# A change to a kernel

A Trainium2 kernel in raw Bass. Each change is traced through the code before it is run; then its result is given, and at the end why.

## The inputs

From the reference program:

~~~python
kernel_name = 'mk_macaron_d1_jaxref_r8_1c05da'
_drawn_inputs = setup_inputs
def setup_inputs(seed: int=0):
    np.random.seed(seed)
    _w = jnp.asarray
    def _L0_attn_setup():
        import jax, jax.numpy as jnp
        import numpy as np
        LR = 0.001
        def _mlp(params, h):
            W1, b1, W2, b2 = params
            return jax.nn.silu(h @ W1 + b1) @ W2 + b2
        key = jax.random.key(seed)
        ks = jax.random.split(key, 6)
        B, S, D = (8, 256, 128)
        sc = 1.0 / np.sqrt(D)
        x = jax.random.normal(ks[0], (B, S, D), dtype=jnp.float32)
        W_Q = jax.random.normal(ks[1], (D, D), dtype=jnp.float32) * sc
        W_KV = jax.random.normal(ks[2], (D, 2 * D), dtype=jnp.float32) * sc
        W1 = jax.random.normal(ks[3], (D, D), dtype=jnp.float32) * sc
        b1 = jnp.zeros((D,), dtype=jnp.float32)
        W2 = jax.random.normal(ks[4], (D, D), dtype=jnp.float32) * sc
        b2 = jnp.zeros((D,), dtype=jnp.float32)
        return {'x': x, 'W_Q': W_Q, 'W_KV': W_KV, 'W1': W1, 'b1': b1, 'W2': W2, 'b2': b2}
    _L0_attn_in = _L0_attn_setup()
    def _L0_ffn_setup():
        import jax, jax.numpy as jnp
        import numpy as np
        TOP_K = 2
        def _mlp(x, w_fc, w_proj):
            return jnp.square(jax.nn.relu(x @ w_fc.T)) @ w_proj.T
        key = jax.random.key(seed)
        ks = jax.random.split(key, 6)
        B, S, D, E = (4, 256, 128, 8)
        d_ff = 4 * D
        x = jax.random.normal(ks[0], (B, S, D), dtype=jnp.float32)
        router_w = jax.random.normal(ks[1], (E, D), dtype=jnp.float32) * 0.02
        w_fc = jax.random.normal(ks[2], (E, d_ff, D), dtype=jnp.float32) * 0.02
        w_proj = jax.random.normal(ks[3], (E, D, d_ff), dtype=jnp.float32) * 0.02
        shared_fc = jax.random.normal(ks[4], (d_ff, D), dtype=jnp.float32) * 0.02
        shared_proj = jax.random.normal(ks[5], (D, d_ff), dtype=jnp.float32) * 0.02
        return {'x': x, 'router_w': router_w, 'w_fc': w_fc, 'w_proj': w_proj, 'shared_fc': shared_fc, 'shared_proj': shared_proj}
    _L0_ffn_in = _L0_ffn_setup()
    _d = {'L0_attn_x': _L0_attn_in['x'], 'L0_attn_W_Q': _L0_attn_in['W_Q'], 'L0_attn_W_KV': _L0_attn_in['W_KV'], 'L0_attn_W1': _L0_attn_in['W1'], 'L0_attn_b1': _L0_attn_in['b1'], 'L0_attn_W2': _L0_attn_in['W2'], 'L0_attn_b2': _L0_attn_in['b2'], 'L0_ffn_router_w': _L0_ffn_in['router_w'], 'L0_ffn_w_fc': _L0_ffn_in['w_fc'], 'L0_ffn_w_proj': _L0_ffn_in['w_proj'], 'L0_ffn_shared_fc': _L0_ffn_in['shared_fc'], 'L0_ffn_shared_proj': _L0_ffn_in['shared_proj']}
    _x0 = _d['L0_attn_x']
    _d['L0_attn_x'] = jax.random.normal(jax.random.fold_in(jax.random.key(seed), 1), (2, 1024, 128), dtype=_x0.dtype)
    del _x0
    return _d
def setup_inputs(seed=0):
    import zlib
    import numpy as np
    out = dict(_drawn_inputs(seed))
    spreads = {'L0_attn_b1': (0.0, 0.1), 'L0_attn_b2': (0.0, 0.1)}
    factors = {'L0_attn_W_KV': 4.576,
     'L0_ffn_router_w': 3.979,
     'L0_ffn_w_fc': 3.785,
     'L0_ffn_w_proj': 3.454}
    for name, (base, spread) in spreads.items():
        noise = np.random.default_rng([zlib.crc32(name.encode()), seed]).standard_normal(out[name].shape)
        drawn = base * np.exp(spread * noise) if base else spread * noise
        out[name] = jnp.asarray(drawn.astype(out[name].dtype))
    for name, factor in factors.items():
        out[name] = (out[name] * factor).astype(out[name].dtype)
    return out
~~~

## The kernel

This version passes the check below. Parts that the changes do not touch are left out, as marked.

~~~python
from contextlib import ExitStack
from dataclasses import dataclass, field
from typing import Any
import concourse.bass as bass
from concourse import mybir
ALU = mybir.AluOpType
ACT = mybir.ActivationFunctionType
AX = mybir.AxisListType
F32 = mybir.dt.float32
F32R = mybir.dt.float32r
I32 = mybir.dt.int32
U32 = mybir.dt.uint32
P = 128
B = 2
S = 1024
T = B * S
STEPS = P // B
NBLK = T // P
# ... lines 19 to 22 left out
TOPK = 2
FJ = 4
F = FJ * P
# ... lines 26 to 29 left out
ROW = P + 2
# ... lines 31 to 36 left out
FIRST_AHEAD = 4
TOL = 3e-5
LR = 1e-3
GRAD = LR * 2.0 / (B * P)
EPS = 1e-5
@dataclass
class Chain:
    h_bank: Any
    y_bank: Any
    d_bank: Any
    t_bank: Any
# ... lines 48 to 53 stand in the diff
    ed: Any
    aa: Any
    ee: Any
    u: Any
    slope: Any
    w1: Any
    w2: Any
    w2t: Any
    b1: Any
    b1_half: Any
    b2: Any
    h_done: Any
    a_done: Any
    th_done: Any
    y_done: Any
    t_done: Any
    aa_mm: Any
    aa_done: Any
    rows_done: Any
    e_done: Any
    u_done: Any
    slope_done: Any
    da_done: Any
    ee_mm: Any
    ee_done: Any
    et_done: Any
    erows_done: Any
    d_done: Any
@dataclass
class Step:
    chain: Chain
    n: int
    m: int
    block: int
    to: int
    old: Any = None
    products: bool = True
    params: int = 0
def mk_macaron(nc, x, wq, wkv, w1, b1, w2, w2t, b2, router, experts, out):
    with ExitStack() as ctx:
        def sb(name, shape, dt=F32):
            return ctx.enter_context(nc.sbuf_tensor(name, shape, dt))
        def psum(name):
            return ctx.enter_context(nc.psum_tensor(name, [P, 512], F32))
        def sem(name):
            return ctx.enter_context(nc.semaphore(name))
        bank = [psum(f"bank{i}") for i in range(8)]
        res = sb("res", [P, NBLK, P])
        rows = sb("rows", [P, TOPK, NBLK, ROW])
        ln = rows[:, 0, :, 0:P]
# ... lines 104 to 112 left out
        w2t_sb = sb("w2t_sb", [P, P])
        b1_sb = sb("b1_sb", [P, 1])
        b2_sb = sb("b2_sb", [P, 1])
        ident = sb("ident", [P, P])
# ... lines 117 to 121 left out
        earlier = sb("earlier", [P, P])
# ... lines 123 to 140 left out
        both = sb("both", [P, NBLK, E])
# ... lines 142 to 154 left out
        k_r = rounded[:, 0, :]
        kk_r = rounded[:, 1, :].rearrange("p (b d) -> p b d", d=P)
# ... lines 157 to 160 left out
        hid_hi = sb("hid_hi", [P, 2, F], F32R)
        hid_lo = sb("hid_lo", [P, 2, F], F32R)
        y_low = sb("y_low", [P, 2, P])
        y_out = sb("y_out", [P, YBUFS, P])
        q_hid = [sq[:, 0, :], sq[:, 1, :], relu[:, 0, :], relu[:, 1, :]]
        unused = sb("unused", [P, 1])
        k_t, v_t = stage[:, 0:T], stage[:, T:2 * T]
        k_rows = stage[:, 2 * T:3 * T].rearrange("p (b d) -> p b d", d=P)
        kk = stage[:, 3 * T:4 * T].rearrange("p (b d) -> p b d", d=P)
        q_t = ln_t
        tiles = stage[:, 0:NT * ROW].rearrange("p (t c) -> p t c", c=ROW)
# ... lines 172 to 189 stand in the diff
        squares = y_out
        slots_dram = [nc.dram_tensor(f"slots_dram{f}", (NT * P, ROW), F32) for f in range(2)]
        y_dram = nc.dram_tensor("y_dram", (TOPK * T, P), F32)
        norms = sb("norms", [P, 4])
        nrm = sb("nrm", [1, 4])
        good = sb("good", [1, 2])
        n_good = sb("n_good", [1, 1])
        flag = sb("flag", [1, 1], I32)
        x_in = sem("x_in")
        weights_in = sem("weights_in")
        consts_made = sem("consts_made")
# ... lines 201 to 253 left out
        params_done = sem("params_done")
# ... lines 255 to 278 left out
        s_upd = sem("s_upd")
        s_params = sem("s_params")
        qh_done = sem("qh_done")
        qa_done = sem("qa_done")
        stored = sem("stored")
        def chain_sems(name):
            return {n: sem(f"{name}_{n}") for n in (
                "h_done", "a_done", "th_done", "y_done", "t_done", "aa_mm", "aa_done", "rows_done", "e_done",
                "u_done", "slope_done", "da_done", "ee_mm", "ee_done", "et_done", "erows_done", "d_done")}
        krow_now, slope = last_ee[:, 0, :], last_ee[:, 1, :]
# ... lines 289 to 298 stand in the diff
            at[0] += 1
            ins.then_inc(dve_step, 1)
            dve.wait_ge(dve_step, at[0])
        def silu_rest(dst, pre, bias, gate):
            return nc.vector.scalar_tensor_tensor(dst, pre, bias, gate, ALU.add, ALU.mult)
        def col(block):
            return bass.ds(block * P, P)
        def rsqrt(dve, at, n):
            X, Y, Z = rs_x[:, 0:n], rs_y[:, 0:n], rs_t[:, 0:n]
            dve_link(dve, nc.vector.tensor_scalar(Z.bitcast(I32), X.bitcast(I32), 1, None, ALU.logical_shift_right), at)
            dve_link(dve, nc.vector.tensor_scalar(Y.bitcast(I32), Z.bitcast(I32), -1.0, float(0x5F3759DF),
                                                  ALU.mult, ALU.add), at)
            for _ in range(3):
                dve_link(dve, nc.vector.tensor_tensor(Z, X, Y, ALU.mult), at)
                dve_link(dve, nc.vector.scalar_tensor_tensor(Z, Z, -0.5, Y, ALU.mult, ALU.mult), at)
                dve_link(dve, nc.vector.scalar_tensor_tensor(Y, Z, 1.5, Y, ALU.add, ALU.mult), at)
# ... lines 315 to 326 left out
        def normalise(dve, at):
            dve.wait_ge(dve_step, at[0])
            dve_link(dve, nc.vector.tensor_scalar(rs_x[:, 0:NBLK], mv[:, :, 1], EPS, None, ALU.add), at)
            rsqrt(dve, at, NBLK)
            for b in range(NBLK):
                nc.vector.tensor_scalar(ln[:, b, :], res[:, b, :], mv[:, b, 0:1], rs_y[:, b:b + 1],
                                        ALU.subtract, ALU.mult).then_inc(ln_done, 1)
        def route(dve, at, f):
# ... lines 335 to 339 left out
            nc.vector.tensor_tensor(logits[:], logits[:], stat1[:].unsqueeze(2).to_broadcast(n3),
                                    ALU.subtract).then_inc(shifted_done, 1)
            dve.wait_ge(exp_done, f + 1)
            dve_link(dve, nc.vector.tensor_reduce(stat1[:], probs[:], AX.X, ALU.add), at)
            dve_link(dve, nc.vector.reciprocal(stat2[:], stat1[:]), at)
            dve_link(dve, nc.vector.tensor_tensor(probs[:], probs[:], stat2[:].unsqueeze(2).to_broadcast(n3),
                                                  ALU.mult), at)
# ... lines 347 to 357 left out
            nc.vector.tensor_tensor(both[:], chosen[:, 0], chosen[:, 1], ALU.add).then_inc(both_done, 1)
            dve_link(dve, nc.vector.tensor_tensor(stat1[:], top[:, :, 0], top[:, :, 1], ALU.add), at)
            dve_link(dve, nc.vector.tensor_scalar(stat1[:], stat1[:], 1e-9, None, ALU.max), at)
            dve_link(dve, nc.vector.reciprocal(stat2[:], stat1[:]), at)
            for k in range(TOPK):
                nc.vector.scalar_tensor_tensor(rows[:, k, :, P + 1], top[:, :, k], 0.5, stat2[:], ALU.mult, ALU.mult)
# ... lines 364 to 366 left out
            dve_link(dve, nc.vector.tensor_tensor_scan(upto[:].rearrange("p e b -> p (e b)"),
                                                       restart[:].rearrange("p e b -> p (e b)"), in_block, 0.0,
                                                       ALU.mult, ALU.add), at)
            dve_link(dve, nc.vector.tensor_tensor(place[:], upto[:, :, NBLK - 1:NBLK].to_broadcast(eb), fill_steps[:],
                                                  ALU.is_gt), at)
            dve_link(dve, nc.vector.tensor_reduce(n_tiles[:], place[:], AX.X, ALU.add), at)
            dve_link(dve, nc.vector.tensor_tensor_scan(end_tile[:], ones[:, 0:E], n_tiles[:], 0.0, ALU.mult,
                                                       ALU.add), at)
            flat = upto[:].rearrange("p e b -> p (e b)")
            dve_link(dve, nc.vector.tensor_tensor(flat, flat, in_block, ALU.subtract), at)
            dve_link(dve, nc.vector.tensor_tensor(flat, flat, before, ALU.add), at)
            dve_link(dve, nc.vector.tensor_tensor(n_tiles[:], end_tile[:], n_tiles[:], ALU.subtract), at)
            dve_link(dve, nc.vector.scalar_tensor_tensor(place[:], n_tiles[:].unsqueeze(2).to_broadcast(eb), float(P),
                                                         upto[:], ALU.mult, ALU.add), at)
            for k in range(TOPK):
                last = nc.vector.tensor_tensor(where[:, k], chosen[:, k], place[:].rearrange("p e b -> p b e"),
                                               ALU.mult)
            dve_link(dve, last, at)
            dve_link(dve, nc.vector.tensor_reduce(slot_f[:], where[:].rearrange("p k b e -> p (k b) e"), AX.X,
                                                  ALU.add), at)
# ... lines 387 to 391 left out
            dve_link(dve, nc.vector.tensor_reduce(expert_f[:].rearrange("p w t -> p (w t)"), passed_e[:], AX.X,
                                                  ALU.add), at)
            dve_link(dve, nc.vector.tensor_tensor(expert_f[:], expert_f[:], digit[:], ALU.mult), at)
            dve_link(dve, nc.vector.tensor_reduce(word_f[:], expert_f[:], AX.X, ALU.add), at)
            nc.vector.tensor_copy(words[:], word_f[:]).then_inc(words_done, 1)
        def add_out_rows(dve, g):
            dve.wait_ge(out_rows_done, g + 1)
            r = res[:].rearrange("p b d -> p (b d)")[:, g * COLS:(g + 1) * COLS]
            return nc.vector.tensor_tensor(r, r, bank[5][:], ALU.add).then_inc(res_done, 1)
        def tiles_of_buf(n):
            return (NT - n + YBUFS - 1) // YBUFS
        def load_params(eng, done):
            for dst, src in ((w1_sb, w1), (w2_sb, w2), (w2t_sb, w2t), (b1_sb, b1.rearrange("(p a) -> p a", a=1)),
                             (b2_sb, b2.rearrange("(p a) -> p a", a=1))):
                eng.dma_start(dst[:], src).then_inc(done, 16)
        def pe_ln_columns(pe, r, g):
# ... lines 408 to 413 left out
            for b in range(GRP):
                last = nc.tensor.transpose(bank[g % 2][:, b * P:(b + 1) * P], ln[:, g * GRP + b, :], ident[:])
# ... lines 416 to 504 left out
        def act_ffn(act, f):
# ... lines 506 to 512 left out
            for g in range(NG):
                act_ln_columns(act, 2 * f, g)
                nc.scalar.copy(lnT_hi[:, g * COLS:(g + 1) * COLS], bank[g % 2][:]).then_inc(lnT_hi_done, 1)
            for g in range(NG):
                nc.scalar.copy(rows[:, 1, g * GRP:(g + 1) * GRP, 0:P], ln[:, g * GRP:(g + 1) * GRP, :])\
# ... lines 518 to 523 left out
        def act_ln_columns(act, r, g):
            act.wait_ge(lnT_done, r * NG + g + 1)
            nc.scalar.copy(ln_t[:, g * COLS:(g + 1) * COLS], bank[g % 2][:]).then_inc(lnT_copied, 1)
        def act_tiles(act, f):
            n0 = f * NTILES
            def transposed(q):
# ... lines 530 to 533 left out
                nc.scalar.copy(tileT_hi[:, q % 2, 0:n], bank[6 + q % 2][:, 0:n]).then_inc(tileT_hi_done, 1)
# ... lines 535 to 539 left out
            def high(i):
# ... lines 541 to 543 left out
                nc.scalar.copy(hid_hi[:, i % 2, :], bank[2 + i % 2][:]).then_inc(hi_done, 1)
            def low_half(i):
# ... lines 546 to 548 left out
                nc.scalar.mul(y_low[:, i % 2, :], bank[4 + i % 2][:, P:2 * P],
# ... lines 550 to 559 left out
        def pe_keys(pe):
            for g in range(NG + 2):
                if g < NG:
                    pe_ln_columns(pe, 1, g)
                if 1 <= g <= NG:
# ... lines 565 to 567 left out
                    for done, w, out_bank in ((kcol_done, wkv_sb[:, 0:P], 2), (vcol_done, wkv_sb[:, P:2 * P], 3),
                                              (qcol_done, wq_sb[:], 4)):
                        if u:
                            pe.wait_ge(done, u)
                        nc.tensor.matmul(bank[out_bank][:], w, ln_t[:, cols], start=True,
                                         stop=True).then_inc(kv_mm_done, 1)
                if g >= 2:
# ... lines 575 to 578 left out
                    for b in range(GRP):
                        last = nc.tensor.transpose(bank[5][:, b * P:(b + 1) * P], k_t[:, col(u * GRP + b)], ident[:])
# ... lines 581 to 583 left out
                    for b in range(GRP):
                        last = nc.tensor.matmul(bank[7][:, b * P:(b + 1) * P], k_t[:, col(u * GRP + b)],
                                                k_t[:, col(u * GRP + b)], start=True, stop=True)
                    last.then_inc(kk_mm_done, 1)
        def act_keys(act):
            for g in range(NG + 2):
                if g < NG:
                    act_ln_columns(act, 1, g)
                if 1 <= g <= NG:
                    u = g - 1
                    act.wait_ge(kv_mm_done, 3 * u + 1)
                    nc.scalar.copy(k_t[:, u * COLS:(u + 1) * COLS], bank[2][:]).then_inc(kcol_done, 1)
                if g >= 2:
                    u = g - 2
                    act.wait_ge(kT_done, u + 1)
                    nc.scalar.copy(k_rows[:, u * GRP:(u + 1) * GRP, :].rearrange("p b d -> p (b d)"),
                                   bank[5][:]).then_inc(krows_copied, 1)
        def dve_keys(dve):
            for u in range(NG + 1):
# ... lines 603 to 608 left out
                if u:
                    dve.wait_ge(kk_mm_done, u)
                    nc.vector.scalar_tensor_tensor(
                        kk[:, (u - 1) * GRP:u * GRP, :], bank[7][:].rearrange("p (b d) -> p b d", d=P), 1.0,
                        kmask[:].rearrange("p b t -> p (b t)").unsqueeze(1).to_broadcast([P, GRP, P]), ALU.add, ALU.mult).then_inc(kk_done, 1)
        START_PARAMS = ("b1_half", "ahead_w1", "ahead_b1_half", "ahead_b1", "ahead_w2", "ahead_b2", "ahead_w2t")
        PARAMS = ("w1", "b1_half", "b1", "ahead_w1", "ahead_b1_half", "ahead_b1", "w2", "b2", "ahead_w2", "ahead_b2",
                  "w2t", "ahead_w2t")
        AHEAD_PARAMS = tuple(name for name in PARAMS if name.startswith("ahead"))
# ... lines 618 to 623 left out
        def first_steps():
            steps = []
            for i in range(FIRST_AHEAD):
                to = 2 if i == FIRST_AHEAD - 1 else i % 2
                steps.append(Step(ahead, i, i, 0, to, steps[-1] if steps else None))
            return steps
        def turn_steps(turn):
            n = FIRST_AHEAD + AHEAD * turn
            earlier = Step(ahead, n - 1, n - 1, turn, 2)
            late, early = [], []
            for r in range(ROUNDS):
                late.append(Step(final, ROUNDS * turn + r, (ROUNDS - 1) * turn + r, turn, r,
# ... lines 636 to 641 stand in the diff
            x, old = step.chain, step.old
            k_now = x.k[:, col(step.block)]
            if step.m:
                pe.wait_ge(x.aa_done, step.m)
            if old is None or old.chain is not x:
                if x is final:
                    pe.wait_ge(old.chain.d_done, old.n + 1)
                    mm(x.h_bank, as_kind(step, old.chain.ed[:, old.to, 1, :]), x.kk[:, step.block, :], stop=False)
                if x is ahead or turn:
                    pe.wait_ge(params_done, params_at(turn, "ahead_w1" if x is ahead else "w1"))
                mm(x.h_bank, x.w1, k_now, start=x is ahead).then_inc(x.h_done, 1)
            else:
                mm(x.h_bank, x.w1, k_now, stop=False)
                pe.wait_ge(x.d_done, old.n + 1)
                mm(x.h_bank, x.ed[:, old.to, 1, :], x.kk[:, step.block, :], start=False).then_inc(x.h_done, 1)
        def pe_y(pe, step, turn):
            x, old = step.chain, step.old
            fresh = old is None or old.chain is not x
            if step.m:
                pe.wait_ge(x.ee_done, step.m)
            if old is not None:
                pe.wait_ge(old.chain.erows_done, old.n + 1)
                if fresh:
                    pe.wait_ge(old.chain.aa_done, old.m + 1)
                mm(x.y_bank, as_kind(step, old.chain.ed[:, old.to, 0, :]), as_kind(step, old.chain.aa[:, old.to, :]),
                   stop=False)
            pe.wait_ge(x.a_done, step.n + 1)
            if fresh and (x is ahead or turn):
                pe.wait_ge(params_done, params_at(turn, "ahead_w2" if x is ahead else "w2"))
# ... lines 671 to 685 stand in the diff
                mm(x.d_bank, as_kind(step, old.chain.ee[:, old.to, :]), x.rows[:, 0:P], stop=False)
            pe.wait_ge(x.e_done, step.n + 1)
# ... lines 688 to 704 stand in the diff
            pe.wait_ge(x.erows_done, step.n + 1)
            mm(x.t_bank, x.rows[:, 0:P], e_now)
            nc.tensor.matmul(x.t_bank[:, P:2 * P + 2], e_now, x.rows[:], start=True, stop=True).then_inc(done, 1)
        def act_silu(act, step, turn):
            x = step.chain
            act.wait_ge(x.h_done, step.n + 1)
            if step.old is None or step.old.chain is not x:
                if x is final and turn == 0:
                    act.wait_ge(params_done, params_at(-1, "b1_half"))
                else:
                    act.wait_ge(params_done, params_at(turn, "ahead_b1" if x is ahead else "b1"))
            nc.scalar.activation(x.a, x.h_bank[:, 0:P], ACT.Silu, bias=x.b1).then_inc(x.a_done, 1)
            nc.scalar.activation(x.th, x.h_bank[:, 0:P], ACT.Tanh, bias=x.b1_half, scale=0.5).then_inc(x.th_done, 1)
        def act_rows(act, step):
            x = step.chain
            act.wait_ge(x.t_done, step.n + 1)
            nc.scalar.copy(x.rows[:, 0:P], x.t_bank[:, 0:P]).then_inc(x.rows_done, 1)
        def act_erows(act, step, turn):
            x = step.chain
            act.wait_ge(x.et_done, step.n + 1)
            if x is final and turn:
                if step.to == ROUNDS - 2:
# ... lines 727 to 733 stand in the diff
            if step.old is None or step.old.chain is not x:
                if x is ahead or turn:
                    dve.wait_ge(params_done, params_at(turn, "ahead_b2" if x is ahead else "b2"))
# ... lines 737 to 747 stand in the diff
            dve.wait_ge(x.da_done, step.n + 1)
            dve.wait_ge(x.slope_done, step.n + 1)
            nc.vector.scalar_tensor_tensor(x.ed[:, step.to, 1, :], x.slope, 1.0, x.d_bank[:, 0:P], ALU.subtract,
                                           ALU.mult).then_inc(x.d_done, 1)
# ... lines 752 to 759 stand in the diff
            nc.gpsimd.tensor_tensor(x.slope, x.u, x.rows[:, 0:P].bitcast(F32), ALU.subtract).then_inc(x.slope_done, 1)
        QY_BANK = (4, 6, 7, 0)
        def mm(out_bank, lhs_t, rhs, start=True, stop=True):
            return nc.tensor.matmul(out_bank[:, 0:P], lhs_t, rhs, start=start, stop=stop)
        mask = nmask[:].rearrange("p b t -> p (b t)")
        W = 2 * FJ * P
        block = ctx.enter_context(nc.Block())
        @block.sync
        def _(sp):
            for b in range(B):
                sp.dma_start(res[b * STEPS:(b + 1) * STEPS, :, :],
# ... lines 771 to 804 left out
        @block.gpsimd
        def _(pool):
            nc.gpsimd.memset(ident[:], 0.0)
            nc.gpsimd.memset(nmask[:], -GRAD)
            nc.gpsimd.memset(kmask[:], 0.5 * GRAD)
            nc.gpsimd.memset(rowmask[:], 0.0)
            nc.gpsimd.memset(ahead_rows[:].bitcast(F32), 1.0)
            nc.gpsimd.memset(last_rows[:], 1.0)
# ... lines 813 to 825 left out
            for k in range(TOPK):
                nc.gpsimd.iota(rows[:, k, :, P].bitcast(I32), pattern=[[P, NBLK]], base=k * T, channel_multiplier=1)
# ... lines 828 to 831 left out
            nc.gpsimd.affine_select(out=ident[:], in_=ident[:], compare_op=ALU.not_equal, fill=1.0, base=0,
# ... lines 833 to 844 left out
            def split_weights(experts):
                for k in experts:
                    pool.wait_ge(w_hi_done, k + 1)
                    nc.gpsimd.tensor_tensor(w_lo[:, k].rearrange("p a n -> p (a n)"), stage[:, k * W:(k + 1) * W],
                                            w_hi[:, k].rearrange("p a n -> p (a n)").bitcast(F32),
                                            ALU.subtract).then_inc(w_lo_done, 1)
            def pool_tiles(f):
                if f == 0:
                    split_weights(range(5))
                for g in range(NG):
                    cols = slice(g * COLS, (g + 1) * COLS)
                    pool.wait_ge(lnT_hi_done, f * NG + g + 1)
                    nc.gpsimd.tensor_tensor(lnT_lo[:, cols], ln_t[:, cols], lnT_hi[:, cols].bitcast(F32),
                                            ALU.subtract).then_inc(lnT_lo_done, 1)
# ... lines 859 to 863 left out
                for b in range(NBLK):
                    for k in range(TOPK):
                        n = k * NBLK + b
                        nc.gpsimd.indirect_dma_start(slots_dram[f].ap(),
                                                     bass.IndirectOffsetOnAxis(slots[:, n:n + 1], 0),
                                                     rows[:, k, b, :], None, bounds_check=NT * P - 1,
# ... lines 870 to 879 left out
            for g in range(NG):
                pool.wait_ge(kcol_done, g + 1)
                nc.gpsimd.tensor_copy(k_r[:, g * COLS:(g + 1) * COLS], k_t[:, g * COLS:(g + 1) * COLS])\
                  .then_inc(kr_done, 1)
                pool.wait_ge(kk_done, g + 1)
                nc.gpsimd.tensor_copy(kk_r[:, g * GRP:(g + 1) * GRP, :], kk[:, g * GRP:(g + 1) * GRP, :])\
                  .then_inc(kkr_done, 1)
            new = last_ed[:, ROUNDS - 1]
            def square_gap(turn):
                pool.wait_ge(gap_made, turn)
                nc.gpsimd.tensor_tensor(gap_sq, gap, gap, ALU.mult).then_inc(gap_squared, 1)
            def add_gap(turn):
                pool.wait_ge(gap_squared, turn)
                pool.wait_ge(new_squared, 1)
                nc.gpsimd.tensor_tensor(squares[:, 2:4, :], squares[:, 2:4, :], gap_sq, ALU.add)\
                  .then_inc(gap_done, 1)
            def square_new(turn):
                nc.gpsimd.tensor_tensor(new_sq, new, new, ALU.mult).then_inc(new_squared, 1)
            def add_new(turn):
                pool.wait_ge(new_squared, turn + 1)
                nc.gpsimd.tensor_tensor(squares[:, 0:2, :], squares[:, 0:2, :], new_sq, ALU.add)\
                  .then_inc(gap_done, 1)
            for step in first_steps():
                pool_slope(pool, step)
            for turn in range(NBLK):
                late, early = turn_steps(turn)
                between = [square_gap, add_gap, square_new, add_new] if turn else []
# ... lines 907 to 920 stand in the diff
            act.wait_ge(consts_made, 2)
            for scratch in slots_dram:
                act.dma_start(scratch.ap().rearrange("(t p) c -> p t c", p=P),
                              pad[:].unsqueeze(1).to_broadcast([P, NT, ROW])).then_inc(filled, 16)
            act_ffn(act, 0)
            act_keys(act)
            act.wait_ge(params_in, 16 * 7)
            act.wait_ge(kcol_done, NG)
            nc.scalar.activation(unused[:], k_t[:, 0:1], ACT.Silu)
            for step in first_steps():
# ... lines 931 to 933 left out
            for turn in range(NBLK):
                late, early = turn_steps(turn)
                for r in range(ROUNDS):
                    act_silu(act, late[r], turn)
                    if early:
                        if r:
                            act_erows(act, early[r - 1], turn)
                        act_silu(act, early[r], turn)
                    act_rows(act, late[r])
                    if early:
                        act_rows(act, early[r])
                    act_erows(act, late[r], turn)
                if early:
                    act_erows(act, early[-1], turn)
            act.wait_ge(flag_done, 1)
            ok = act.value_load(flag[0:1, 0:1], min_val=0, max_val=1)
            with act.If(ok == 0):
                act.wait_ge(params_in, 16 * 12)
                with act.Fori(0, NBLK) as c:
                    act.wait_ge(s_upd, c * STEPS + 1)
                    nc.scalar.copy(krow_now[:], k_rows[:, bass.ds(c, 1), :].rearrange("p a d -> p (a d)"))\
                      .then_inc(s_know, 1)
                    with act.Fori(0, STEPS) as t:
# ... lines 957 to 960 left out
                        nc.scalar.copy(a_rows[:], bank[5][:, 0:P]).then_inc(s_arows, 1)
                        act.wait_ge(s_slopeT, n1)
                        nc.scalar.copy(slope_rows[:], bank[7][:, 0:P]).then_inc(s_sloperows, 1)
# ... lines 964 to 970 left out
                    act.wait_ge(out_rows_done, g - 1)
                nc.scalar.activation(q_out[:, g % 2, :], bank[QY_BANK[g]][:], ACT.Identity,
                                     bias=b2_sb[:]).then_inc(outT_copied, 1)
            act_ffn(act, 1)
        @block.vector
        def _(dve):
            at = [0]
            dve.sem_inc(s_params, 1)
            def update(params, signal):
                for w, sums, count in params:
# ... lines 981 to 1009 stand in the diff
                    moved_by(f.b2, f.t_bank[:, 2 * P:2 * P + 1], -GRAD, f.b2)
                if more:
                    dve.wait_ge(ahead_upd2, turn + 2)
                    if turn >= 0:
                        dve.wait_ge(params_done, params_at(turn + 1, "b2"))
                    moved_by(a.w2, a.t_bank[:, 0:P], -GRAD, f.w2)
                    moved_by(a.b2, a.t_bank[:, 2 * P:2 * P + 1], -GRAD, f.b2)
                if turn >= 0:
                    moved_by(f.w2t, f.t_bank[:, P:2 * P], -GRAD, f.w2t)
                if more:
                    if turn >= 0:
                        dve.wait_ge(params_done, params_at(turn + 1, "w2t"))
                    moved_by(a.w2t, a.t_bank[:, P:2 * P], -GRAD, f.w2t)
# ... lines 1023 to 1028 left out
            def tiles_of(f):
                n0 = f * NTILES
                def transposed(q):
                    dve.wait_ge(tileT_hi_done, f * NQ + q + 1)
                    n = min(GRP, NT - q * GRP) * P
                    nc.vector.tensor_tensor(tileT_lo[:, q % 2, 0:n], bank[6 + q % 2][:, 0:n],
                                            tileT_hi[:, q % 2, 0:n].bitcast(F32), ALU.subtract)\
                      .then_inc(tileT_lo_done, 1)
                def squared(i):
# ... lines 1038 to 1040 left out
                    nc.vector.tensor_tensor(sq[:, i % 2, :], bank[i % 2][:], relu[:, i % 2, :], ALU.mult)\
                      .then_inc(sq_done, 1)
                def low(i):
                    dve.wait_ge(hi_done, n0 + i + 1)
                    nc.vector.tensor_tensor(hid_lo[:, i % 2, :], bank[2 + i % 2][:],
                                            hid_hi[:, i % 2, :].bitcast(F32), ALU.subtract).then_inc(lo_done, 1)
                def shared_first(i):
                    dve.wait_ge(proj_done, n0 + i + 1)
                    nc.vector.scalar_tensor_tensor(res[:, i, :], bank[4 + i % 2][:, 0:P], 0.5, res[:, i, :],
                                                   ALU.mult, ALU.add).then_inc(shared_half, 1)
                def shared_second(i):
                    dve.wait_ge(shared_half, f * NS + i + 1)
                    nc.vector.scalar_tensor_tensor(res[:, i, :], bank[4 + i % 2][:, P:2 * P], 0.5, res[:, i, :],
                                                   ALU.mult, ALU.add).then_inc(y_made, 1)
                def routed(i):
# ... lines 1056 to 1060 left out
                    nc.vector.scalar_tensor_tensor(y_out[:, t % YBUFS, :], bank[4 + i % 2][:, 0:P],
                                                   tiles[:, t, P + 1:P + 2], y_low[:, i % 2, :], ALU.mult,
                                                   ALU.add).then_inc(y_made, 1)
# ... lines 1064 to 1076 left out
            def add_routed(f):
                r = res[:].rearrange("p b d -> p (b d)")
                dve.wait_ge(y_made, f * NTILES + NS)
                for n in range(NG + 1):
                    if n < NG:
                        g = slice(n * COLS, (n + 1) * COLS)
                        dve.wait_ge(y_in[n], 32 * (f + 1))
                        nc.vector.tensor_tensor(r[:, g], r[:, g], y_rows[:, 0, g], ALU.add).then_inc(y_added, 1)
                    if n:
                        g = slice((n - 1) * COLS, n * COLS)
                        dve.wait_ge(y_added, f * NG + n)
                        nc.vector.tensor_tensor(r[:, g], r[:, g], y_rows[:, 1, g], ALU.add).then_inc(res_done, 1)
# ... lines 1089 to 1105 left out
            for turn in range(NBLK):
                late, early = turn_steps(turn)
                for r in range(ROUNDS):
                    dve_e(dve, late[r], turn)
                    if early:
                        dve_e(dve, early[r], turn)
                    dve_d(dve, late[r])
                    dve_ee(dve, late[r])
                    if early:
                        dve_d(dve, early[r])
                        dve_ee(dve, early[r])
                update_params(turn, bool(early))
            dve.wait_ge(gap_done, 2 * NBLK)
            nc.vector.tensor_reduce(norms[:], squares[:], AX.X, ALU.add).then_inc(norms_done, 1)
            dve.wait_ge(total_done, 1)
            dve_link(dve, nc.vector.tensor_copy(nrm[:], bank[7][0:1, 0:4]), at)
            dve_link(dve, nc.vector.scalar_tensor_tensor(good[:], nrm[:, 0:2], TOL * TOL, nrm[:, 2:4],
                                                         ALU.mult, ALU.is_ge), at)
            dve_link(dve, nc.vector.tensor_tensor(n_good[:], good[:, 0:1], good[:, 1:2], ALU.mult), at)
            dve.wait_ge(params_done, len(START_PARAMS) + len(AHEAD_PARAMS) + (NBLK - 1) * len(PARAMS) + 6)
# ... lines 1126 to 1128 left out
            with dve.If(ok == 0):
                dve.wait_ge(params_in, 16 * 12)
                with dve.Fori(0, NBLK) as c:
                    with dve.Fori(0, STEPS) as t:
# ... lines 1133 to 1135 left out
                        nc.vector.tensor_scalar(v_now[:], v_t[:, col(c)], b2_sb[:], GRAD, ALU.subtract,
                                                ALU.mult).then_inc(s_step, 1)
# ... lines 1138 to 1141 left out
                        nc.vector.scalar_tensor_tensor(e_t[:], bank[1][:, 0:P], GRAD, v_now[:], ALU.mult,
                                                       ALU.subtract).then_inc(s_e, 1)
                        dve.wait_ge(s_a, n + 1)
                        nc.vector.scalar_tensor_tensor(slope_u[:], sg[:], 1.0, a_t[:], ALU.subtract,
                                                       ALU.mult).then_inc(s_step, 1)
                        dve.wait_ge(s_step, 3 * n + 2)
                        nc.vector.tensor_tensor(slope[:], sg[:], slope_u[:], ALU.subtract).then_inc(s_slope, 1)
                        dve.wait_ge(s_eT, n + 1)
                        nc.vector.tensor_scalar(ed_rows[:, 0, 0, :], bank[6][:, 0:P], own, None,
                                                ALU.mult).then_inc(s_ed, 1)
                        dve.wait_ge(s_da, n + 1)
                        dve.wait_ge(s_sloperows, n + 1)
                        nc.vector.tensor_tensor(ed_rows[:, 1, 1, :], bank[2][:, 0:P], slope_rows[:],
                                                ALU.mult).then_inc(s_step, 1)
                        dve.wait_ge(s_step, 3 * n + 3)
                        nc.vector.tensor_scalar(ed_rows[:, 0, 1, :], ed_rows[:, 1, 1, :], own, None,
                                                ALU.mult).then_inc(s_ed, 1)
# ... lines 1159 to 1174 left out
        def _(pe):
# ... lines 1176 to 1194 left out
            for turn in range(NBLK):
                late, early = turn_steps(turn)
                for r in range(ROUNDS):
                    pe_h(pe, late[r], turn)
                    if early:
                        if r:
                            pe_products(pe, early[r - 1])
                        elif early[0].block % GRP == 0:
                            pe.wait_ge(kr_done, early[0].block // GRP + 1)
                            pe.wait_ge(kkr_done, early[0].block // GRP + 1)
# ... lines 1205 to 1224 left out
            with pe.If(ok == 0):
                pe.wait_ge(params_in, 16 * 12)
                with pe.Fori(0, NBLK) as c:
                    with pe.Fori(0, STEPS) as t:
# ... lines 1229 to 1231 left out
                        mm(bank[0], w1_sb[:], k_t[:, col(c)]).then_inc(s_h, 1)
                        pe.wait_ge(s_a, n + 1)
                        mm(bank[1], w2_sb[:], a_t[:]).then_inc(s_y, 1)
                        nc.tensor.transpose(bank[5][:, 0:P], a_t[:], ident[:]).then_inc(s_aT, 1)
                        pe.wait_ge(s_e, n + 1)
                        mm(bank[2], e_t[:], w2t_sb[:]).then_inc(s_da, 1)
                        nc.tensor.transpose(bank[6][:, 0:P], e_t[:], ident[:]).then_inc(s_eT, 1)
                        pe.wait_ge(s_slope, n + 1)
                        nc.tensor.transpose(bank[7][:, 0:P], slope[:], ident[:]).then_inc(s_slopeT, 1)
# ... lines 1241 to 1289 left out
~~~

## The check

Each version is built for the chip and then run in the instruction-level simulator with its race detector on. The run must end, and the outputs must be finite and agree with the reference within bounds. A version can fail by a data race, a semaphore race, a deadlock, NaN or inf, wrong values, a read of memory that it has not written, or a refusal by the build. The simulator fills memory that was never written with NaN and refuses most reads of bytes that still belong to an earlier tile.

## Change 1, to the kernel above

~~~diff
--- before.py
+++ after.py
@@ -48,6 +48,7 @@
     k: Any
     kk: Any
     a: Any
+    merged: Any
     th: Any
     rows: Any
     e: Any
@@ -172,18 +173,19 @@
         y_rows = stage[:, NT * ROW:NT * ROW + TOPK * T].rearrange("p (k n) -> p k n", k=TOPK)
         q_out = stage[:, 4 * T:4 * T + 2 * COLS].rearrange("p (b n) -> p b n", n=COLS)
         ahead_ed = hid_hi[:].rearrange("p a (b c d) -> p (a b) c d", c=2, d=P)[:, 0:3]
-        ahead_a, ahead_e = (hid_hi[:, 1, n * P:(n + 1) * P] for n in (2, 3))
         ahead_aa, ahead_ee = hid_lo[:, 0, 0:3 * P], hid_lo[:, 1, 0:3 * P]
         ahead_aa, ahead_ee = (v.rearrange("p (a d) -> p a d", d=P) for v in (ahead_aa, ahead_ee))
         ahead_w1, ahead_w2 = (hid_lo[:, n, 3 * P:4 * P] for n in range(2))
-        ahead_w2t = sb("ahead_w2t", [P, P], F32R)
+        ahead_moving = sb("ahead_moving", [P, 4, P], F32R)
+        ahead_w2t, ahead_e, ident_r, ahead_a = (ahead_moving[:, n, :] for n in range(4))
         ahead_rows = sb("ahead_rows", [P, P + 2], F32R)
         ahead_th, ahead_u, ahead_slope, last_a, last_e, last_th, last_u, last_slope = (
             sq[:, n // FJ, n % FJ * P:(n % FJ + 1) * P] for n in range(8))
         ahead_b1, ahead_b1_half, ahead_b2 = (sb(n, [P, 1]) for n in ("ahead_b1", "ahead_b1_half", "ahead_b2"))
         last_rows = sb("last_rows", [P, P + 2])
         last_ed = sb("last_ed", [P, 3, 2, P])
-        last_aa, last_ee = (sb(n, [P, 2, P]) for n in ("last_aa", "last_ee"))
+        last_aa = sb("last_aa", [P, 2, P])
+        last_ee = y_low
         b1_half = sb("b1_half", [P, 1])
         gap, gap_sq, new_sq = (relu[:, n // 2, n % 2 * 2 * P:(n % 2 + 1) * 2 * P].rearrange("p (a d) -> p a d", d=P)
                                for n in range(3))
@@ -289,10 +291,10 @@
         v_now, sg = last_aa[:, 0, :], last_aa[:, 1, :]
         a_t, a_rows, e_t, ed_rows = last_a, last_rows[:, 0:P], last_e, last_ed
         slope_u, slope_rows = last_u, last_slope
-        ahead = Chain(bank[0], bank[1], bank[2], bank[3], k_r, kk_r, ahead_a[:], ahead_th[:], ahead_rows, ahead_e[:],
+        ahead = Chain(bank[0], bank[1], bank[2], bank[3], k_r, kk_r, ahead_a, ahead_moving, ahead_th[:], ahead_rows, ahead_e,
                       ahead_ed, ahead_aa, ahead_ee, ahead_u[:], ahead_slope[:], ahead_w1[:], ahead_w2[:],
-                      ahead_w2t[:], ahead_b1[:], ahead_b1_half[:], ahead_b2[:], **chain_sems("ahead"))
-        final = Chain(bank[4], bank[5], bank[6], bank[7], k_t, kk, last_a[:], last_th[:], last_rows, last_e[:],
+                      ahead_w2t, ahead_b1[:], ahead_b1_half[:], ahead_b2[:], **chain_sems("ahead"))
+        final = Chain(bank[4], bank[5], bank[6], bank[7], k_t, kk, last_a[:], None, last_th[:], last_rows, last_e[:],
                       last_ed, last_aa, last_ee, last_u[:], last_slope[:], w1_sb[:], w2_sb[:],
                       w2t_sb[:], b1_sb[:], b1_half[:], b2_sb[:], **chain_sems("final"))
         def dve_link(dve, ins, at):
@@ -636,6 +638,14 @@
                                  late[-1] if r else earlier, r < ROUNDS - 1))
                 early.append(Step(ahead, n + r, n + r, turn + 1, r, early[-1] if r else None))
             return late, early if turn < NBLK - 1 else []
+        def part(x, what):
+            at = {"aT": (x.t_bank, 0), "thT": (x.t_bank, 2 if x.merged else 1), "aa": (x.t_bank, 1) if x.merged
+                  else (x.h_bank, 0), "da": (x.d_bank, 0), "ee": (x.d_bank, 1) if x.merged else (x.y_bank, 0),
+                  "eT": (x.t_bank, 3 if x.merged else 2)}
+            into, n = at[what]
+            return into[:, n * P:(n + 1) * P]
+        def sums_bank(x):
+            return x.y_bank if x.merged else x.d_bank
         def as_kind(step, ap):
             return ap.bitcast(F32) if step.chain is final and step.old.chain is ahead else ap
         def pe_h(pe, step, turn):
@@ -671,15 +681,34 @@
             mm(x.y_bank, x.w2, x.a, start=old is None).then_inc(x.y_done, 1)
             if fresh and (x is ahead or turn):
                 pe.wait_ge(params_done, params_at(turn, "ahead_w2t" if x is ahead else "w2t"))
+            if x.merged:
+                if step.n:
+                    pe.wait_ge(x.erows_done, step.n)
+                nc.tensor.matmul(x.t_bank[:, 0:2 * P], x.a, x.merged[:, 2:4, :], start=True, stop=True)
+                pe.wait_ge(x.th_done, step.n + 1)
+                nc.tensor.transpose(part(x, "thT"), x.th, ident[:]).then_inc(x.t_done, 1)
+                return
             if step.n:
                 pe.wait_ge(x.erows_done, step.n)
-            nc.tensor.transpose(x.t_bank[:, 0:P], x.a.bitcast(F32), ident[:])
+            nc.tensor.transpose(part(x, "aT"), x.a, ident[:])
             pe.wait_ge(x.th_done, step.n + 1)
-            nc.tensor.transpose(x.t_bank[:, P:2 * P], x.th, ident[:]).then_inc(x.t_done, 1)
+            nc.tensor.transpose(part(x, "thT"), x.th, ident[:]).then_inc(x.t_done, 1)
             if step.products:
                 mm(x.h_bank, x.a, x.a).then_inc(x.aa_mm, 1)
         def pe_da(pe, step):
             x, old = step.chain, step.old
+            if x.merged:
+                if step.n:
+                    pe.wait_ge(x.d_done, step.n)
+                    pe.wait_ge(x.ee_done, step.m)
+                pe.wait_ge(x.e_done, step.n + 1)
+                done = nc.tensor.matmul(x.d_bank[:, 0:2 * P], x.e, x.merged[:, 0:2, :], start=True,
+                                        stop=old is None)
+                if old is not None:
+                    pe.wait_ge(x.rows_done, step.n + 1)
+                    done = mm(x.d_bank, x.ee[:, old.to, :], x.rows[:, 0:P], start=False)
+                done.then_inc(x.da_done, 1)
+                return
             if old is not None:
                 pe.wait_ge(x.rows_done, step.n + 1)
                 pe.wait_ge(old.chain.ee_done, old.m + 1)
@@ -688,17 +717,17 @@
             mm(x.d_bank, x.e, x.w2t, start=old is None).then_inc(x.da_done, 1)
         def pe_products(pe, step):
             x = step.chain
-            if step.products:
+            if step.products and not x.merged:
                 mm(x.y_bank, x.e, x.e).then_inc(x.ee_mm, 1)
             pe.wait_ge(x.rows_done, step.n + 1)
             pe.wait_ge(x.u_done, step.n + 1)
-            nc.tensor.transpose(x.t_bank[:, 2 * P:3 * P], x.e.bitcast(F32), ident[:]).then_inc(x.et_done, 1)
+            nc.tensor.transpose(part(x, "eT"), x.e.bitcast(F32), ident[:]).then_inc(x.et_done, 1)
         def pe_update1(pe, step, done):
             x = step.chain
             d_now = x.ed[:, step.to, 1, :]
             pe.wait_ge(x.d_done, step.n + 1)
-            mm(x.d_bank, k_rows[:, step.block, :], d_now.bitcast(F32))
-            nc.tensor.matmul(x.d_bank[:, P:P + 2], d_now, x.rows[:, P:P + 2], start=True, stop=True).then_inc(done, 1)
+            mm(sums_bank(x), k_rows[:, step.block, :], d_now.bitcast(F32))
+            nc.tensor.matmul(sums_bank(x)[:, P:P + 2], d_now, x.rows[:, P:P + 2], start=True, stop=True).then_inc(done, 1)
         def pe_update2(pe, step, done):
             x = step.chain
             e_now = x.ed[:, step.to, 0, :]
@@ -727,7 +756,7 @@
                     act.wait_ge(gap_made, turn)
                 elif step.to == ROUNDS - 1:
                     act.wait_ge(new_squared, turn + 1)
-            nc.scalar.copy(x.ed[:, step.to, 0, :], x.t_bank[:, 2 * P:3 * P]).then_inc(x.erows_done, 1)
+            nc.scalar.copy(x.ed[:, step.to, 0, :], part(x, "eT")).then_inc(x.erows_done, 1)
         def dve_e(dve, step, turn):
             x = step.chain
             dve.wait_ge(x.y_done, step.n + 1)
@@ -737,11 +766,14 @@
             nc.vector.scalar_tensor_tensor(x.e, x.y_bank[:, 0:P], x.b2, v_t[:, col(step.block)], ALU.add,
                                            ALU.subtract).then_inc(x.e_done, 1)
             if step.products:
-                dve.wait_ge(x.aa_mm, step.m + 1)
-                nc.vector.scalar_tensor_tensor(x.aa[:, step.to, :], x.h_bank[:, 0:P], 1.0, mask, ALU.add,
+                if x.merged:
+                    dve.wait_ge(x.rows_done, step.n + 1)
+                else:
+                    dve.wait_ge(x.aa_mm, step.m + 1)
+                nc.vector.scalar_tensor_tensor(x.aa[:, step.to, :], part(x, "aa"), 1.0, mask, ALU.add,
                                                ALU.mult).then_inc(x.aa_done, 1)
             dve.wait_ge(x.rows_done, step.n + 1)
-            nc.vector.scalar_tensor_tensor(x.u, x.rows[:, 0:P].bitcast(F32), 1.0, x.t_bank[:, P:2 * P], ALU.subtract,
+            nc.vector.scalar_tensor_tensor(x.u, x.rows[:, 0:P].bitcast(F32), 1.0, part(x, "thT"), ALU.subtract,
                                            ALU.mult).then_inc(x.u_done, 1)
         def dve_d(dve, step):
             x = step.chain
@@ -752,8 +784,11 @@
         def dve_ee(dve, step):
             x = step.chain
             if step.products:
-                dve.wait_ge(x.ee_mm, step.m + 1)
-                nc.vector.tensor_tensor(x.ee[:, step.to, :], x.y_bank[:, 0:P], mask, ALU.mult).then_inc(x.ee_done, 1)
+                if x.merged:
+                    dve.wait_ge(x.da_done, step.n + 1)
+                else:
+                    dve.wait_ge(x.ee_mm, step.m + 1)
+                nc.vector.tensor_tensor(x.ee[:, step.to, :], part(x, "ee"), mask, ALU.mult).then_inc(x.ee_done, 1)
         def pool_slope(pool, step):
             x = step.chain
             pool.wait_ge(x.u_done, step.n + 1)
@@ -907,14 +942,14 @@
                 for r in range(ROUNDS):
                     for step in late[r:r + 1] + early[r:r + 1]:
                         pool_slope(pool, step)
-                        for part in between[:1 if early else 2]:
-                            part(turn)
-                        between = between[1 if early else 2:]
+                    for check in between[:2]:
+                        check(turn)
+                    between = between[2:]
                 pool.wait_ge(final.erows_done, ROUNDS * (turn + 1))
                 pool.wait_ge(final.d_done, ROUNDS * (turn + 1))
                 nc.gpsimd.tensor_tensor(gap, new, last_ed[:, ROUNDS - 2], ALU.subtract).then_inc(gap_made, 1)
-            for part in (square_gap, add_gap, square_new, add_new):
-                part(NBLK)
+            for check in (square_gap, add_gap, square_new, add_new):
+                check(NBLK)
             pool_tiles(1)
         @block.scalar
         def _(act):
@@ -981,29 +1016,30 @@
                     dve.wait_ge(s_upd, count)
                     nc.vector.tensor_tensor(w, w, sums, ALU.subtract).then_inc(signal, 1)
             def start_params():
+                nc.vector.tensor_copy(ident_r, ident[:])
                 nc.vector.tensor_scalar(b1_half[:], b1_sb[:], 0.5, None, ALU.mult).then_inc(params_done, 1)
                 nc.vector.tensor_copy(ahead_w1[:], w1_sb[:]).then_inc(params_done, 1)
                 nc.vector.tensor_scalar(ahead_b1_half[:], b1_sb[:], 0.5, None, ALU.mult).then_inc(params_done, 1)
                 nc.vector.tensor_copy(ahead_b1[:], b1_sb[:]).then_inc(params_done, 1)
                 nc.vector.tensor_copy(ahead_w2[:], w2_sb[:]).then_inc(params_done, 1)
                 nc.vector.tensor_copy(ahead_b2[:], b2_sb[:]).then_inc(params_done, 1)
-                nc.vector.tensor_copy(ahead_w2t[:], w2t_sb[:]).then_inc(params_done, 1)
+                nc.vector.tensor_copy(ahead_w2t, w2t_sb[:]).then_inc(params_done, 1)
             def moved_by(dst, sums, rate, src):
                 nc.vector.scalar_tensor_tensor(dst, sums, rate, src, ALU.mult, ALU.add).then_inc(params_done, 1)
             def update_params(turn, more):
                 f, a = final, ahead
                 if turn >= 0:
                     dve.wait_ge(upd1_done, turn + 1)
-                    moved_by(f.w1, f.d_bank[:, 0:P], 0.5 * GRAD, f.w1)
-                    moved_by(f.b1_half, f.d_bank[:, P:P + 1], 0.25 * GRAD, f.b1_half)
-                    moved_by(f.b1, f.d_bank[:, P:P + 1], 0.5 * GRAD, f.b1)
+                    moved_by(f.w1, sums_bank(f)[:, 0:P], 0.5 * GRAD, f.w1)
+                    moved_by(f.b1_half, sums_bank(f)[:, P:P + 1], 0.25 * GRAD, f.b1_half)
+                    moved_by(f.b1, sums_bank(f)[:, P:P + 1], 0.5 * GRAD, f.b1)
                 if more:
                     dve.wait_ge(ahead_upd1, turn + 2)
                     if turn >= 0:
                         dve.wait_ge(params_done, params_at(turn + 1, "b1"))
-                    moved_by(a.w1, a.d_bank[:, 0:P], 0.5 * GRAD, f.w1)
-                    moved_by(a.b1_half, a.d_bank[:, P:P + 1], 0.25 * GRAD, f.b1_half)
-                    moved_by(a.b1, a.d_bank[:, P:P + 1], 0.5 * GRAD, f.b1)
+                    moved_by(a.w1, sums_bank(a)[:, 0:P], 0.5 * GRAD, f.w1)
+                    moved_by(a.b1_half, sums_bank(a)[:, P:P + 1], 0.25 * GRAD, f.b1_half)
+                    moved_by(a.b1, sums_bank(a)[:, P:P + 1], 0.5 * GRAD, f.b1)
                 if turn >= 0:
                     dve.wait_ge(upd2_done, turn + 1)
                     moved_by(f.w2, f.t_bank[:, 0:P], -GRAD, f.w2)
~~~

### Trace

1. The hunks in order.
 - `Chain` gains `merged` between `a` and `th`.
 - `ahead_moving` [P,4,P] F32R holds w2t, e, ident_r and a. `last_ee` becomes an alias of `y_low`.
 - Both `Chain(...)` calls are rewritten.
 - `part` maps names to PSUM columns; `sums_bank` gives `y_bank` for the merged chain.
 - `pe_y` and `pe_da` get 256-column matmuls for ahead. `pe_products` drops the ee product for it.
 - `pe_update1` and `update_params` go through `sums_bank`.
 - `act_erows`, `dve_e` and `dve_ee` read through `part`, and two waits change.
 - Pool: the `between` calls are regrouped and `part` is renamed `check`.
 - `start_params` writes `ident_r`.

2. Positional fields. The order is k, kk, a, merged, th, rows, e. The ahead call gives `k_r, kk_r, ahead_a, ahead_moving, ahead_th[:], ahead_rows, ahead_e`; the final call gives `k_t, kk, last_a[:], None, last_th[:], last_rows, last_e[:]`. Both line up. For final, `part` gives aT 0, thT 1, eT 2, aa in `h_bank` and ee in `y_bank`, the former places. The dropped bitcast on `x.a` touches only `last_a`, a slice of `sq` like `last_th`, which is transposed without one.

3. Space. `ahead_moving` takes 2048 bytes per partition. `ahead_w2t` (512) and the old `last_ee` (1024) go, so growth is 512 bytes.

4. Who writes `ident_r` before the first read? `nc.vector.tensor_copy(ident_r, ident[:])` carries no increment. The next Vector instruction increments `params_done`, and PE's first ahead step waits for `params_done` up to "ahead_w1" and later "ahead_w2t". The Trainium skill states that VectorE's queue is strict FIFO; `dve_link(dve, last, at)` over the two `where` writes likewise covers the earlier one. Is `ident` itself ready? The call site is left out, but the same function writes `ahead_w1` into `hid_lo`, which the first expert tiles use; PE had by then transposed with `ident` for them. 1.0 is exact in F32R. Slot 0 alone is rewritten later, by `moved_by(a.w2t...)`.

5. `pe_y`, ahead step 0: no `step.n` wait. The matmul writes `t_bank[:, 0:256]` = a.T @ [ident, a], that is aT and aa; the transpose of th goes to 256:384 and increments `t_done`. The stationary `x.a` and the moving part are both F32R, 256 columns fit one bank, and out and moving have 256 elements per partition (moving as 2 x 128). PE queue order puts the matmul before the transpose, so `t_done` covers both. At step n, `erows_done >= n` precedes.

6. Does that wait cover every reader of bank 3? ACT copies aT, giving `rows_done`. DVE waits `rows_done`, reads aa (128:256), then reads thT and increments `u_done`. PE waits `rows_done` and `u_done` before eT goes to 384:512; ACT reads eT and increments `erows_done`. The aa read sits before u on the same FIFO queue, so `u_done` implies it. ACT's and DVE's reads are apart, since both DVE reads wait on `rows_done`. The bank is never held by two engines. `pe_update2` waits `erows_done`, and the next turn's first `pe_y` waits "ahead_w2t", the last entry of `PARAMS`, after the sums are read. Closed.

7. Bank 0 (`h_bank`) lost aa. `pe_h` step n waits `aa_done >= m`; aa needed `rows_done`, which needed `t_done`, after PE waited `th_done`. Both Silu and Tanh reads are finished before the bank is rewritten. `pe_y` relies on the same wait for `aa[:, old.to]`.

8. `pe_da`, step 0: `old` is None, so one matmul writes `d_bank[:, 0:256]` = e.T @ [w2t, e] and increments `da_done`. Step 1: waits `d_done >= 1`, `ee_done >= 1`, `e_done >= 2`, writes with start, then waits `rows_done` and adds ee.T @ rows into 0:128 without start. The Trainium skill's PSUM page says a matmul without the first flag adds where the bit is set; the 256-column write set it and nothing starts another group in bank 2 between. The ee half never receives `stop=True`, but that page gives the last flag no effect on hardware. The sum is the former one, in the other order.

9. Does ee's reader race? `dve_ee` waits `da_done >= n+1`, raised by the last matmul, and reads 128:256 of bank 2 after `dve_d`. PE's next write there waits both counts. ahead's update 1, which waits only for `d_done`, would have met the ee read in this bank; it now goes to `y_bank`.

10. Bank 1 as `sums_bank(ahead)`. `pe_update1` waits `d_done >= n+1`; `dve_e`'s read of y precedes it on DVE, and ee no longer lives there. Writes are 0:128 and 128:130, each starting; the second clears bits, not data. The next ahead write into bank 1 is an early first step with `old` None, so its only y matmul follows `params_at(turn, "ahead_w2")`, which comes after "ahead_b1" in `PARAMS`. DVE's reads are `sums_bank(a)`, matching. Final still uses `d_bank` on both sides.

11. Overwrites in SBUF. `e` at step n+1 is written after `y_done`, behind PE's transpose of the old e in queue. `a` is written after `h_done`, behind the products. `ee[:, to]` is written after `da_done(n+1)`; the read of slot `old.to` is earlier in PE order, and `late[0]`'s read of ahead slot 2 precedes `early[2]`.

12. `last_ee = y_low`. In phase 0 ACT writes `y_low` and DVE's `routed` reads it; DVE writes `last_ee` only later, after `add_routed`'s waits on `y_in`. In phase 1 ACT writes again only after `flag_done`, which DVE raises after the final turns. The fallback's `krow_now` and `slope` finish before `act_ffn(act, 1)` too, since its `res` work depends on the later output rows. Both tensors are F32 [P,2,P].

13. Deadlock. aa now waits `rows_done`, but u already waited on it at that place, with e issued before. `rows_done` needs only `pe_y` and ACT. `dve_ee` needs `da_done`, which `dve_d` already waited for. No new edge turns back.

14. Pool. `last_ed` has three slots, so r runs 0 to 2: after r=0 come square_gap and add_gap, after r=1 square_new and add_new. All four run before pool's slope for `late[2]`, which gates DVE's rewrite of `last_ed[:, 2]`. ACT's wait on `new_squared` at `late[2]` needs only `early[1]`'s slope, whose rows ACT issued earlier.

15. Weighing. The riskiest new access is the DVE read of aa from bank 3 under ACT and PE traffic; `dve.wait_ge(x.rows_done, step.n + 1)` and PE's wait on `u_done` close it. What remains open is builder acceptance of the 3-D moving operand and the truth test on `x.merged`, on which the Trainium skill does not say. No fault follows from the printed lines, so the forecast is a pass.

Verdict before the run: it passes the check (chance of passing: 83 in 100).

### Result

The version passed the check. It also gave the right result on a Trainium2 chip.

## Why change 1 passed

A near version failed with a data race:

~~~text
PsumBankConflict: PSUM bank conflict (core 0): DVE READ(bank3) and the earlier PE WRITE(bank3) both use PSUM bank 3, partitions 0-31, and nothing orders them: the earlier instruction is PE instruction #962 and engine DVE is only synchronized with PE instructions through #961.
Prior Instruction I-8884 :  PE Matmult wait:S[ahead_th_done]>=1 out=[dt.float32@bank3_set+256:[[512, 128], [1, 128]]] in=[dt.float32@ident_set:[[128, 128], [1, 128]], dt.float32@sq_set:[[1024, 128], [1, 128]]] start_tensor_calc=True stop_tensor_calc=True is_transpose=True tile_size=(128, 128) tile_position=(0, 0)  update:S[ahead_t_done]++1
[cut]
~~~

From that version to this one (the hunks that bear on the fault; 5 others are left out):

~~~diff
--- before.py
+++ after.py
@@ -682,8 +684,6 @@
             if x.merged:
                 if step.n:
-                    pe.wait_ge(x.u_done, step.n)
-                    pe.wait_ge(x.rows_done, step.n)
-                nc.tensor.matmul(x.t_bank[:, 0:2 * P], x.a, x.merged[:, 2:4, :], start=True, stop=True)\
-                  .then_inc(x.aa_mm, 1)
+                    pe.wait_ge(x.erows_done, step.n)
+                nc.tensor.matmul(x.t_bank[:, 0:2 * P], x.a, x.merged[:, 2:4, :], start=True, stop=True)
                 pe.wait_ge(x.th_done, step.n + 1)
                 nc.tensor.transpose(part(x, "thT"), x.th, ident[:]).then_inc(x.t_done, 1)
@@ -773,5 +767,8 @@
                                            ALU.subtract).then_inc(x.e_done, 1)
             if step.products:
-                dve.wait_ge(x.aa_mm, step.m + 1)
+                if x.merged:
+                    dve.wait_ge(x.rows_done, step.n + 1)
+                else:
+                    dve.wait_ge(x.aa_mm, step.m + 1)
                 nc.vector.scalar_tensor_tensor(x.aa[:, step.to, :], part(x, "aa"), 1.0, mask, ALU.add,
                                                ALU.mult).then_inc(x.aa_done, 1)
~~~

The easiest place to break was bank 3, where the merged matmul now writes aT and aa together: `nc.tensor.matmul(x.t_bank[:, 0:2 * P], x.a, x.merged[:, 2:4, :], start=True, stop=True)`. PE's very next instruction transposes `x.th` into columns 256:384 of the same bank, so a DVE read of aa released by the matmul alone meets that transpose.

The near version did exactly this. It raised `aa_mm` on the matmul and let DVE wait for `aa_mm`. The message names PE #962, the transpose with `wait:S[ahead_th_done]>=1` and `out=[dt.float32@bank3_set+256`, and says DVE is synchronized only through #961. That #961 is the matmul is likely, since it stands directly before.

Here `dve.wait_ge(x.rows_done, step.n + 1)` precedes the aa read. `rows_done` comes from ACT's copy of aT, which waited for `t_done`, raised by the transpose, so PE and ACT are both out of the bank. Afterwards `pe.wait_ge(x.u_done, step.n + 1)` keeps the eT transpose behind DVE's two reads, and `erows_done` keeps the next step's matmul behind ACT's read.

The rule is in the message and the Trainium skill's PSUM page: different columns of one bank still collide, so order goes by bank and quadrant.

The trace in hindsight. Step 6 decided it and step 15 named the right access and line. Three phrases are false. Step 4: "Slot 0 alone is rewritten later"; slots 1 and 3 of `ahead_moving` are `ahead_e` and `ahead_a`, which DVE and ACT rewrite at every ahead step, and only the `ident_r` slot stays. Step 8: "The ee half never receives `stop=True`"; with `stop=old is None`, every ahead step whose `old` is None sets it. Step 14: "needs only `early[1]`'s slope"; `add_gap` stands before `square_new` on Pool and waits for `gap_squared` and `new_squared`.

Steps 4, 11, 12 and 14 lean partly on left-out lines: the call of `start_params`, part of PE's order, the raiser of `flag_done`, the value of `ROUNDS` and the first increment of `new_squared`. The result settles step 15's doubts: the build took the 3-D moving operand and the truth test on `x.merged`.

To carry over. When a matmul is widened so that a second product shares a PSUM bank with a later PE write, check that the reader waits for that later write or that the write waits for the reader; a wait for the matmul that made its columns is not enough.
